# A change to a kernel

A Trainium2 kernel in raw Bass. Each change is traced through the code before it is run; then its result is given, and at the end why.

## The inputs

From the reference program:

~~~python
kernel_name = 'mk_xattn_seq_d1_seqx_r4_d6b856'
~~~

The reference program's inputs, by name, type and shape:

~~~text
x: float32 [16, 256, 320]
ctx_2048: float32 [16, 256, 512]
fside_Bx4x4_0: float32 [16, 4, 4]
L0_xattn_w_q: float32 [320, 320]
L0_xattn_w_k: float32 [512, 320]
L0_xattn_w_v: float32 [512, 320]
L0_xattn_w_k_ip: float32 [512, 320]
L0_xattn_w_v_ip: float32 [512, 320]
L0_xattn_w_out: float32 [320, 320]
L0_xattn_b_out: float32 [320]
~~~

## The kernel

This version passes the check below. Parts that the changes do not touch are left out, as marked.

~~~python
import numpy as np
import concourse.bass as bass
from concourse import mybir
from contextlib import ExitStack
B, S, D, C = 16, 256, 320, 512
H, DH = 20, 16
NIP = 4
KEYS = 256
TEXT = KEYS - 2 * NIP
NSP = KEYS - TEXT
GRID = 16
NEG = -10000.0
PAIRS = H // 2
GB = 2
GROUPS = B // GB
GT = GB * S
QUADS = H // 4
OC = -(-H // 8)
SCALE = DH ** -0.5
P = 128
XC, CC = 3, C // P
OT = S // P
MT_ROWS = [128, 128, 64]
VW = 2 * D
HEAD = 64
MASKS = 1 + NIP
KINDS = 4
MAX_AT = (7, 15)
HALF = PAIRS // 2
SLOTS = 3
TILES = 10
LONE = 15
LAST_HOST = B - 5
def xattn(nc, x, xT, ctxT, ctx_sp, bbox, wq, wk, wv, wk_ip, wv_ip, wo, bias, grid, kaux, vones, out):
    f32, f32r = mybir.dt.float32, mybir.dt.float32r
    ALU = mybir.AluOpType
    ACT = mybir.ActivationFunctionType
    AX = mybir.AxisListType
    q_parts = nc.dram_tensor("q_parts", [2, D, B * S], f32, kind="Internal").ap()
    k_parts = nc.dram_tensor("k_parts", [2, D, B * KEYS], f32, kind="Internal").ap()
    v_rows = nc.dram_tensor("v_rows", [B, 2, P, D], f32, kind="Internal").ap()
    v_sp_rows = nc.dram_tensor("v_sp_rows", [B, NSP, D], f32, kind="Internal").ap()
    aux_rows = nc.dram_tensor("aux_rows", [B, 2 * DH, S], f32, kind="Internal").ap()
    max_rows = nc.dram_tensor("max_rows", [2, 32, S], f32, kind="Internal").ap()
    kaux_rows = nc.dram_tensor("kaux_rows", [2 * DH, KEYS], f32, kind="Internal").ap()
    ctx = ExitStack()
    with ctx:
        def sb(name, shape, dt=f32):
            return ctx.enter_context(nc.sbuf_tensor(name, shape, dt))
        def sem(name):
            return ctx.enter_context(nc.semaphore(name))
# ... lines 52 to 55 left out
        o_turned = sb("o_turned", [P, SLOTS * 2 * S])
# ... lines 57 to 63 left out
        row_buf = sb("row_buf", [P, 2, 2 * 32])
# ... lines 65 to 68 left out
        wk_hl = sb("wk_hl", [P, 2, CC, D], f32r)
        wv_hl = sb("wv_hl", [P, 2, CC, D], f32r)
        qk_out = sb("qk_out", [P, 3, 2, GT], f32r)
        v_out = sb("v_out", [P, 2, D])
        v_stage = sb("v_stage", [P, 2, D])
        text_mask = sb("text_mask", [P, 2 + B])
        boxes = sb("boxes", [B * NIP, 4])
        zeros = sb("zeros", [B, S])
        stack2 = sb("stack2", [P, PAIRS * (S + KEYS)], f32r)
        c_hi = sb("c_hi", [P, CC, GT], f32r)
        c_lo = sb("c_lo", [P, CC, GT], f32r)
        raw = sb("raw", [P, XC * GT])
        sp_ctx_hl = stack2[:, 0:2 * CC * P].rearrange("p (s c n) -> p s c n", s=2, c=CC)
        q_stacks = [q_stack[:, 0, :], q_stack[:, 1, :], stack2[:, 0:PAIRS * S]]
# ... lines 83 to 89 left out
        o_norm_t = o_all[:, at + 2 * OC * S:at + 3 * OC * S].rearrange("p (c j n) -> p c j n", c=OC, n=32)
        def c_raw(g, h):
            cols = o_all[:, at:at + 2 * GT] if g < 2 and h == 1 else raw[:, 0:2 * GT]
            return cols.rearrange("p (c n) -> p c n", c=2)
        def x_raw(g):
            cols = o_all[:, 0:XC * GT] if g < 2 else raw[:, :]
            return cols.rearrange("p (c n) -> p c n", c=XC)
        flat_p = probs[:, :, :].rearrange("p a n -> p (a n)")
        wkip_raw, wvip_raw, wk_raw = (
            flat_p[:, i * CC * D:(i + 1) * CC * D].rearrange("p (c n) -> p c n", c=CC) for i in range(3))
        vsp_out = flat_p[:, 2 * CC * D:2 * CC * D + D]
        wq_raw, wv_raw = (v_cur[:, i, 0:2, :].rearrange("p k n -> p (k n)")[:, 0:n * D].rearrange(
            "p (c n) -> p c n", c=n) for i, n in ((0, XC), (1, CC)))
        sp_raw = o_turned[:, 2 * XC * P:2 * XC * P + CC * P].rearrange("p (c n) -> p c n", c=CC)
        ksp_parts = o_turned[:, 0:2 * XC * P].bitcast(f32r).rearrange("p (s m n) -> p s m n", s=2, m=XC)
        x_res = x_all[:, 0:2 * OT * D].rearrange("p (u t n) -> p u t n", u=2, t=OT)
        parts = x_all[0:B * NIP, :].rearrange("p (k n) -> p k n", k=6)
        grid_sb, inside, box_mask, dummy_mask = parts[:, 0:2, :], parts[:, 2, :], parts[:, 3, :], parts[0:B, 4, :]
        box_sum = text_mask[0:B * NIP, 2:2 + B]
        def bank(name, n):
            return ctx.enter_context(nc.psum_tensor(name, [P, n * 512], f32))
        score_t = bank("score_t", 2)
        score_q = bank("score_q", 4)
        pv = bank("pv", 1)
        pj = bank("pj", 1)
        def double(b):
            return b == 0 or b - 1 > LAST_HOST
        def score_both(b, p):
            if double(b) and p % 2:
                return score_t[:, :] if b == 0 else score_q[:, 1024:2048]
            return score_q[:, 0:1024]
        def score_bank(b, p, e):
            return score_both(b, p)[:, 512 * e:512 * e + 512]
        def key_bank(b, p):
            return score_q[:, 0:1024] if b == B - 1 and p % 2 else score_t[:, :]
        def out_bank(b, t):
            return score_t[:, 0:D] if b == B - 1 and t else pj[:, 0:D]
        def score_pair(b, p):
            return score_both(b, p).rearrange("p (e t n) -> p e t n", e=2, t=2)
        lone_banks = [pj[:, :], pv[:, :], score_t[:, 0:512], score_t[:, 512:1024], score_q[:, 1536:2048]]
        host_banks = [score_q[:, 1024:1536], score_q[:, 1536:2048]]
        def tile_bank(n):
            return lone_banks[n % 5] if n < LONE else host_banks[n % 2]
# ... lines 133 to 135 left out
        ld = {n: sem("loaded_" + n) for n in ("sp", "wkip", "wvip", "wq", "wk", "wv", "small", "boxes")}
# ... lines 137 to 139 left out
        x_high, c_high = sem("x_high"), sem("c_high")
        x_split, c_split = sem("x_split"), sem("c_split")
        x_tail = sem("x_tail")
        tile_ready = sem("tile_ready")
        hi_done, lo_done = sem("hi_done"), sem("lo_done")
        v_evac = sem("v_evac")
        qk_stored = [sem(f"qk_stored{r}") for r in range(3)]
        v_stored = [sem("v_stored0"), sem("v_stored1")]
        ksp_ready, ksp_hi, ksp_lo = sem("ksp_ready"), sem("ksp_hi"), sem("ksp_lo")
        ksp_stored = sem("ksp_stored")
        vsp_ready, vsp_done = sem("vsp_ready"), sem("vsp_done")
        sp_stored = sem("sp_stored")
        preset, mask_step, mask_done = sem("preset"), sem("mask_step"), sem("mask_done")
        covered_ready = sem("covered_ready")
        kaux_stored, kaux_loaded = sem("kaux_stored"), sem("kaux_loaded")
        aux_stored = sem("aux_stored")
        stack_loaded = [sem(f"stack_loaded{w}") for w in range(3)]
        v_loaded, v_spread = sem("v_loaded"), sem("v_spread")
        vsp_loaded = [sem("vsp_loaded0"), sem("vsp_loaded1")]
        xr_loaded = [sem("xr_loaded0"), sem("xr_loaded1")]
        sq_ready, max_done = sem("sq_ready"), sem("max_done")
        rows_turned = sem("rows_turned")
        rows_stored = sem("rows_stored")
        rows_loaded = [sem("rows_loaded0"), sem("rows_loaded1")]
        st_ready, exp_done = sem("st_ready"), sem("exp_done")
        pv_ready, o_evac = sem("pv_ready"), sem("o_evac")
        turned, inv_done, scaled = sem("turned"), sem("inv_done"), sem("scaled")
        biased = sem("biased")
        o_added = sem("o_added")
        o_ready = sem("o_ready")
        out_ready, out_done, out_stored = sem("out_ready"), sem("out_done"), sem("out_stored")
        def need(eng, s, value):
            if not isinstance(value, int) or value > 0:
                eng.wait_ge(s, value)
        def values_of(par, kind, h):
            return v_cur[:, par, kind, 2 * DH * h:2 * DH * (h + 1)]
        def slots(par, kind):
            r = v_cur[:, par, kind, :].rearrange("p (h s n) -> p h s n", h=H, s=2)
            return r[:, :, 0, :], r[:, :, 1, :]
        def q_cols(w, p, e, a, n):
            return q_stacks[w][HEAD * e:HEAD * e + HEAD, p * S + a:p * S + a + n]
        def k_cols(w, p, e, a, n):
            return k_stacks[w][HEAD * e:HEAD * e + HEAD, p * KEYS + a:p * KEYS + a + n]
        def rows_of(stack, kind):
            return stack[kind::KINDS, :].rearrange("p (a n) -> p a n", a=PAIRS).bitcast(f32)
        def turned_blocks(n):
            k = n % SLOTS
            return o_turned[:, k * 2 * S:(k + 1) * 2 * S].rearrange("p (j n) -> p j n", n=32)
        slot = lambda u, p: (PAIRS * u + p) % 4
        def there(b):
            return 0 <= b < B
        def hosted(t):
            return -1 <= t <= LAST_HOST
        def tile_due(t, p):
            if p % 2:
                return None
            n = 5 * (t + 4) + p // 2 - 1
            return n if (hosted(t) if p else hosted(t - 1)) else None
        def tile_freed(eng, n):
            g, j = n // TILES, n % TILES
            if 3 <= j < 7:
                eng.wait_ge(v_evac, 4 * g + j - 2)
            else:
                eng.wait_ge(lo_done, 6 * g + (j if j < 3 else j - 4) + 1)
        block = ctx.enter_context(nc.Block())
        @block.sync
        def _(sp):
            def rows(a):
                return a.rearrange("(c p) n -> p c n", p=P)
            def load_wq():
                sp.dma_start(wq_raw[:, 0:2, :], rows(wq[0:256, :])).then_inc(ld["wq"], 16)
                for at in (0, 64):
                    sp.dma_start(wq_raw[at:at + 64, 2, :], wq[256:320, :]).then_inc(ld["wq"], 16)
            def load_c(g, h):
                if g < 2:
                    need(sp, c_split, 2 * g + h - 1)
                elif h == 0:
                    need(sp, x_tail, g if g > 2 else 0)
                    sp.wait_ge(c_split, 2 * g)
                else:
                    sp.wait_ge(c_split, 2 * g + 1)
                sp.dma_start(c_raw(g, h), rows(ctxT[h * 256:h * 256 + 256, g * GT:(g + 1) * GT]))\
                    .then_inc(c_loaded[h], 16)
            def load_x(g):
                need(sp, x_tail, g)
                if g >= 2:
                    sp.wait_ge(c_split, 2 * g + 2)
                cols = slice(g * GT, (g + 1) * GT)
                sp.dma_start(x_raw(g)[:, 0:2, :], rows(xT[0:256, cols])).then_inc(x_loaded, 16)
                for at in (0, 64):
                    sp.dma_start(x_raw(g)[at:at + 64, 2, :], xT[256:320, cols]).then_inc(x_loaded, 16)
            def store_tile(n):
                g, j = n // TILES, n % TILES
                if 3 <= j < 7:
                    t = j - 3
                    sp.wait_ge(v_evac, 4 * g + t + 1)
                    dst = v_rows.rearrange("b k p n -> (b k) p n")[2 * GB * g + t]
                    sp.dma_start(dst, v_out[:, t % 2, :]).then_inc(v_stored[t % 2], 16)
                else:
                    store_qk(g, j if j < 3 else j - 4)
            def store_qk(g, j):
                m, r, ring = j % 3, MT_ROWS[j % 3], j % 3
                src = qk_out[0:r, ring, :, :].bitcast(f32)
                sp.wait_ge(lo_done, 6 * g + j + 1)
                for s in range(2):
                    if j >= 3:
                        sp.dma_start(q_parts[s, m * P:m * P + r, g * GT:(g + 1) * GT], src[:, s, :])\
                            .then_inc(qk_stored[ring], 16)
                    else:
                        dst = k_parts[s].rearrange("p (b n) -> p b n", n=KEYS)[
                            m * P:m * P + r, g * GB:(g + 1) * GB, 0:TEXT]
                        sp.dma_start(dst, src[:, s].rearrange("p (b n) -> p b n", b=GB)[:, :, 0:TEXT])\
                            .then_inc(qk_stored[ring], 16)
            def store_rows(b, h):
                sp.wait_ge(rows_turned, 2 * b + h + 1)
                sp.dma_start(max_rows[h].rearrange("r (t i n) -> i r t n", t=2, i=4),
                             row_buf[:, h, :].rearrange("p (t n) -> p t n", t=2)).then_inc(rows_stored, 16)
            def load_rows(b, h):
                sp.wait_ge(rows_stored, 16 * (2 * b + h + 1))
                dst = q_stacks[b % 3][2 * DH - 1::2 * DH, h * HALF * S:(h + 1) * HALF * S]
                sp.dma_start(dst.rearrange("p (a n) -> p a n", a=HALF).bitcast(f32),
                             max_rows[h][0:4 * HALF, :].rearrange("(a x) n -> x a n", x=4)).then_inc(rows_loaded[h], 16)
            sp.dma_start(wk_raw, rows(wk)).then_inc(ld["wk"], 16)
            for h in range(2):
                load_c(0, h)
            sp.dma_start(wv_raw, rows(wv)).then_inc(ld["wv"], 16)
            load_x(0)
            sp.dma_start(wq_raw[:, 0:2, :], rows(wq[0:256, :])).then_inc(ld["wq"], 16)
            for at in (0, 64):
                sp.dma_start(wq_raw[at:at + 64, 2, :], wq[256:320, :]).then_inc(ld["wq"], 16)
            sp.dma_start(sp_raw, rows(ctx_sp)).then_inc(ld["sp"], 16)
            sp.dma_start(wkip_raw, rows(wk_ip)).then_inc(ld["wkip"], 16)
            sp.dma_start(wvip_raw, rows(wv_ip)).then_inc(ld["wvip"], 16)
            def load_small():
                sp.dma_start(wo_sb[:, :, :], rows(wo)).then_inc(ld["small"], 16)
                sp.dma_start(bias_sb[:, :], bias.broadcast_to([P, D])).then_inc(ld["small"], 16)
            def load_q(b, j):
                src = q_parts[j // 2, :, b * S:(b + 1) * S].rearrange("(a er) n -> er a n", a=PAIRS)
                sp.dma_start(rows_of(q_stacks[b % 3], j), src).then_inc(stack_loaded[b % 3], 16)
            def load_aux(b):
                sp.dma_start(rows_of(q_stacks[b % 3], KINDS - 1),
                             aux_rows[b].unsqueeze(1).broadcast_to([2 * DH, PAIRS, S])).then_inc(stack_loaded[b % 3], 16)
            def load_k(b, j):
                src = k_parts[j % 2, :, b * KEYS:(b + 1) * KEYS].rearrange("(a er) n -> er a n", a=PAIRS)
                sp.dma_start(rows_of(k_stacks[b % 3], j), src).then_inc(stack_loaded[b % 3], 16)
            def load_stack_k(b):
                for r in range(3):
                    sp.wait_ge(qk_stored[r], 32 * (2 * (b // GB) + 1))
                for j in range(3):
                    load_k(b, j)
            def load_stack_q(b):
                for r in range(3):
                    sp.wait_ge(qk_stored[r], 32 * (2 * (b // GB) + 2))
                for j in range(3):
                    load_q(b, j)
                load_aux(b)
            def load_values(b):
                for r in range(2):
                    sp.wait_ge(v_stored[r], 32 * (b // GB + 1))
                need(sp, v_spread, 2 * b)
                sp.dma_start(v_stage[:, :, :], v_rows[b].rearrange("k p n -> p k n")).then_inc(v_loaded, 16)
                sp.dma_start(slots(b % 2, 2)[0][P - NSP:P], v_sp_rows[b].rearrange("p (h n) -> p h n", h=H))\
                    .then_inc(vsp_loaded[b % 2], 16)
            def load_residual(b):
                sp.dma_start(x_res[:, b % 2, :, :], rows(x[b * S:(b + 1) * S, :])).then_inc(xr_loaded[b % 2], 16)
            def store_out(b):
                sp.wait_ge(out_done, OT * (b + 1))
                sp.dma_start(rows(out[b * S:(b + 1) * S, :]), out_sb[:, :, :]).then_inc(out_stored, 16)
            def lone(first, last):
                for n in range(first, last):
                    store_tile(n)
            lone(0, 5)
            for h in range(2):
                load_c(1, h)
            lone(5, 7)
            load_x(1)
            lone(7, 10)
            sp.wait_ge(ksp_stored, 96)
            load_stack_k(0)
            sp.wait_ge(aux_stored, 96)
            load_stack_q(0)
            lone(10, 12)
            sp.wait_ge(sp_stored, 16)
            load_small()
            lone(12, 14)
            def batch(t):
                host, next_, ahead = hosted(t), there(t + 1), there(t + 2)
                g = (t + 4) // 2
                if t >= 0:
                    load_rows(t, 1)
                if hosted(t - 1) or t == -1:
                    store_tile(5 * (t + 4) - 1)
                if host and t % 2 == 0:
                    load_x(g)
                if host and t % 2 and g + 1 < GROUPS:
                    load_c(g + 1, 0)
                if ahead:
                    need(sp, st_ready, PAIRS * t)
                    load_stack_k(t + 2)
                if next_:
                    need(sp, pv_ready, QUADS * t)
                    load_values(t + 1)
                if there(t - 2):
                    store_out(t - 2)
                if t >= 0:
                    load_residual(t)
                if host:
                    store_tile(5 * (t + 4))
                if ahead:
                    load_stack_q(t + 2)
                if next_:
                    store_rows(t + 1, 0)
                if host:
                    store_tile(5 * (t + 4) + 1)
                if next_:
                    load_rows(t + 1, 0)
                if host and t % 2 and g + 1 < GROUPS:
                    load_c(g + 1, 1)
                if host:
                    store_tile(5 * (t + 4) + 2)
                    store_tile(5 * (t + 4) + 3)
                if next_:
                    store_rows(t + 1, 1)
# ... lines 363 to 371 left out
        def _(pool):
# ... lines 373 to 383 left out
            for e in range(2):
                pool.dma_start(aux_of[:, e, MASKS:DH, :], zeros[:, :].unsqueeze(1).broadcast_to(
                    [B, DH - MASKS, S])).then_inc(aux_stored, 16)
            pool.wait_ge(mask_done, 1)
            for e in range(2):
# ... lines 389 to 391 left out
            for par in range(2):
                pool.memset(slots(par, 0)[1], 1.0).then_inc(preset, 1)
                pool.wait_ge(preset, 5 + 3 * par)
                for kind in (1, 2):
                    pool.tensor_scalar(slots(par, kind)[1], slots(par, 0)[1], text_mask[:, kind - 1:kind], None,
                                       ALU.mult).then_inc(preset, 1)
            pool.wait_ge(ld["wvip"], 16)
            pool.wait_ge(kaux_stored, 16)
            for w in range(3):
                pool.dma_start(rows_of(k_stacks[w], KINDS - 1),
                               kaux_rows.unsqueeze(1).broadcast_to([2 * DH, PAIRS, KEYS])).then_inc(kaux_loaded, 16)
            for m, r in enumerate(MT_ROWS):
                pool.wait_ge(ksp_lo, m + 1)
                for s in range(2):
                    pool.dma_start(k_parts[s, m * P:m * P + r, :].rearrange("p (b n) -> p b n", b=B)[:, :, TEXT:KEYS],
                                   ksp_parts[0:r, s, m, :].rearrange("p (b n) -> p b n", b=B).bitcast(f32))\
                        .then_inc(ksp_stored, 16)
            pool.wait_ge(vsp_done, 1)
            pool.dma_start(v_sp_rows.rearrange("b p n -> (b p) n"), vsp_out[:, :]).then_inc(sp_stored, 16)
            def spread_values(b):
                pool.wait_ge(v_loaded, 16 * (b + 1))
                need(pool, pv_ready, QUADS * (b - 1))
                for kind in range(2):
                    pool.tensor_copy(slots(b % 2, kind)[0], v_stage[:, kind, :].rearrange("p (h n) -> p h n", h=H))\
                        .then_inc(v_spread, 1)
            def split_c(g, h):
                cc = slice(2 * h, 2 * h + 2)
                pool.wait_ge(c_high, 2 * g + h + 1)
                pool.tensor_tensor(c_lo[:, cc, :], c_raw(g, h), c_hi[:, cc, :].bitcast(f32),
                                   ALU.subtract).then_inc(c_split, 1)
            def normalise(b):
                u = b % 2
                pool.wait_ge(xr_loaded[u], 8 * (b - u) + 16)
                pool.tensor_tensor(x_res[:, u, :, :], x_res[:, u, :, :],
                                   bias_sb[:, :].unsqueeze(1).broadcast_to([P, OT, D]), ALU.add).then_inc(biased, 1)
                for k in range(QUADS):
                    n = QUADS * b + k
                    out = turned_blocks(n)[:, :, 0:DH]
                    if hosted(b) and b % 2 and (b + 4) // 2 + 1 < GROUPS and k in SPLIT_C_LO:
                        split_c((b + 4) // 2 + 1, SPLIT_C_LO[k])
                    if k == 2 and b + 1 < B:
                        spread_values(b + 1)
                    pool.wait_ge(inv_done, n + 1)
                    pool.tensor_tensor(out, out, inv_cols[:, n % SLOTS, :].unsqueeze(2).broadcast_to(
                        [P, 2 * S // 32, DH]), ALU.mult).then_inc(scaled, 1)
                    pool.wait_ge(scaled, n + 1)
                    need(pool, o_ready, OC * (b - 1) + k // 2 + 1)
                    half = (k % 2) * DH
                    pool.tensor_tensor(o_norm_t[:, k // 2, :, half:half + DH], out[:, 0:S // 32, :],
                                       out[:, S // 32:, :], ALU.add).then_inc(o_added, 1)
            spread_values(0)
            for h in range(2):
                split_c(2, h)
            pool.wait_ge(ld["small"], 32)
            for b in range(B):
                normalise(b)
        @block.scalar
        def _(act):
            def high(dst, src, loaded, value):
                act.wait_ge(loaded, value)
                nc.scalar.activation(dst, src, ACT.Copy).then_inc(w_high, 1)
            def split_c(g, h):
                if h == 0:
                    need(act, tile_ready, TILES * (g - 1) + 7)
                act.wait_ge(c_loaded[h], 16 * (g + 1))
                nc.scalar.activation(c_hi[:, 2 * h:2 * h + 2, :], c_raw(g, h), ACT.Copy).then_inc(c_high, 1)
            def split_x(g):
                act.wait_ge(x_loaded, 48 * (g + 1))
                need(act, tile_ready, TILES * g)
                nc.scalar.activation(x_hi[:, :, :], x_raw(g), ACT.Copy).then_inc(x_high, 1)
            def tile(n):
                g, j = n // TILES, n % TILES
                act.wait_ge(tile_ready, n + 1)
                if 3 <= j < 7:
                    t = j - 3
                    need(act, v_stored[t % 2], 16 * (2 * g + t // 2))
                    out, src = v_out[:, t % 2, :], tile_bank(n)[:, 0:D]
                    if t % 2:
                        nc.scalar.activation(out, src, ACT.Copy, scale=text_mask[:, 0:1]).then_inc(v_evac, 1)
                    else:
                        nc.scalar.activation(out, src, ACT.Copy).then_inc(v_evac, 1)
                else:
                    j = j if j < 3 else j - 4
                    r = MT_ROWS[j % 3]
                    need(act, qk_stored[j % 3], 32 * (2 * g + j // 3))
                    nc.scalar.activation(qk_out[0:r, j % 3, 0, :], tile_bank(n)[0:r, :], ACT.Copy).then_inc(hi_done, 1)
            high(wk_hl[:, 0], wk_raw, ld["wk"], 16)
            for h in range(2):
                split_c(0, h)
            tile(0)
            split_x(0)
            high(wv_hl[:, 0], wv_raw, ld["wv"], 16)
# ... lines 484 to 491 left out
            for m, r in enumerate(MT_ROWS):
                act.wait_ge(ksp_ready, m + 1)
                nc.scalar.activation(ksp_parts[0:r, 0, m, :], ksp_out[m][0:r, :], ACT.Copy).then_inc(ksp_hi, 1)
            act.wait_ge(vsp_ready, 1)
            nc.scalar.activation(vsp_out, vsp_psum, ACT.Copy).then_inc(vsp_done, 1)
            for n in range(5, 7):
                tile(n)
            for h in range(2):
                split_c(1, h)
            for n in range(7, 10):
                tile(n)
            tile(10)
            split_x(1)
            for n in range(11, 14):
                tile(n)
            def evacuate(b, k):
                n = QUADS * b + k
                act.wait_ge(pv_ready, n + 1)
                need(act, turned, n + 1 - SLOTS)
                nc.scalar.activation(o_raw[:, n % SLOTS, :], pv[:, :], ACT.Copy).then_inc(o_evac, 1)
            def batch(t):
                g = (t + 4) // 2
                for p in range(PAIRS):
                    if there(t):
                        act.wait_ge(st_ready, PAIRS * t + p + 1)
                        if p % 2 == 0:
                            need(act, pv_ready, QUADS * t + (p - 4) // 2 + 1)
                        nc.scalar.activation(probs[:, slot(t % 2, p), :], key_bank(t, p), ACT.Exp, scale=SCALE)\
                            .then_inc(exp_done, 1)
                    n = tile_due(t, p) if t >= 0 or p else LONE - 1
                    if n is not None:
                        tile(n)
                    for k, off in EVACUATE.get(p, ()):
                        if there(t + off):
                            evacuate(t + off, k)
                    if hosted(t) and t % 2 and g + 1 < GROUPS and p in SPLIT_C_HI:
                        split_c(g + 1, SPLIT_C_HI[p])
                    if hosted(t) and t % 2 == 0 and p == SPLIT_X_HI:
                        split_x(g)
            batch(-1)
            act.wait_ge(sp_stored, 16)
            for t in range(B + 1):
                batch(t)
        @block.vector
        def _(dve):
            steps = [0]
            def then(ins):
                steps[0] += 1
                ins.then_inc(mask_step, 1)
                dve.wait_ge(mask_step, steps[0])
            def box_masks():
                dve.wait_ge(ld["boxes"], 48)
                gx, gy = grid_sb[:, 0, :], grid_sb[:, 1, :]
                side = lambda c: boxes[:, c:c + 1]
# ... lines 546 to 550 left out
            def dummy_masks():
                dve.wait_ge(covered_ready, 1)
                nc.vector.tensor_scalar(dummy_mask, covered, 1.0, NEG / SCALE, ALU.min, ALU.mult)\
                    .then_inc(mask_done, 1)
            n_low = [0]
            def low(dst, raw, hi):
                n_low[0] += 1
                dve.wait_ge(w_high, n_low[0])
                nc.vector.tensor_tensor(dst, raw, hi.bitcast(f32), ALU.subtract).then_inc(w_low, 1)
            def split_c(g, h):
                cc = slice(2 * h, 2 * h + 2)
                dve.wait_ge(c_high, 2 * g + h + 1)
                nc.vector.tensor_tensor(c_lo[:, cc, :], c_raw(g, h), c_hi[:, cc, :].bitcast(f32),
                                        ALU.subtract).then_inc(c_split, 1)
            def split_x(g):
                dve.wait_ge(x_high, g + 1)
                nc.vector.tensor_tensor(x_lo[:, :, :], x_raw(g)[:, 0:2, :], x_hi[:, 0:2, :].bitcast(f32),
                                        ALU.subtract).then_inc(x_split, 1)
                nc.vector.tensor_tensor(x_hi[64:128, 2, :], x_raw(g)[64:128, 2, :],
                                        x_hi[64:128, 2, :].bitcast(f32), ALU.subtract).then_inc(x_tail, 1)
            def tile(n):
                g, j = n // TILES, n % TILES
                if 3 <= j < 7:
                    return
                j = j if j < 3 else j - 4
                r = MT_ROWS[j % 3]
                dve.wait_ge(hi_done, 6 * g + j + 1)
                nc.vector.tensor_tensor(qk_out[0:r, j % 3, 1, :], tile_bank(n)[0:r, :],
                                        qk_out[0:r, j % 3, 0, :].bitcast(f32), ALU.subtract)\
                    .then_inc(lo_done, 1)
            def maxima(b, p):
                h, at = p // HALF, 4 * (p % HALF)
                if at == 0:
                    need(dve, rows_turned, 2 * b + h - 1)
                dve.wait_ge(sq_ready, PAIRS * b + p + 1)
                both = score_pair(b, p)
                nc.vector.tensor_reduce(out=max_cols[:, h, :, at:at + 4:2].rearrange("p t e -> p e t"),
                                        in_=both[:, :, :, 0:TEXT], op=ALU.max, axis=AX.X, negate=True)
                nc.vector.tensor_reduce(out=max_cols[:, h, :, at + 1:at + 4:2].rearrange("p t e -> p e t"),
                                        in_=both[:, :, :, TEXT:KEYS], op=ALU.max, axis=AX.X, negate=True)\
                    .then_inc(max_done, 1)
            def turn(b, h):
                dve.wait_ge(max_done, PAIRS * b + HALF * (h + 1))
                need(dve, rows_stored, 16 * (2 * b + h - 1))
                nc.vector.transpose(row_buf[:, h, :].rearrange("p (t n) -> p t n", t=2),
                                    max_cols[:, h, :, :].bitcast(f32)).then_inc(rows_turned, 1)
            low(wk_hl[:, 1], wk_raw, wk_hl[:, 0])
            for h in range(2):
                split_c(0, h)
            box_masks()
# ... lines 601 to 608 left out
            low(wkip_hl[:, 1], wkip_raw, wkip_hl[:, 0])
            low(wvip_hl[:, 1], wvip_raw, wvip_hl[:, 0])
            for m, r in enumerate(MT_ROWS):
                dve.wait_ge(ksp_hi, m + 1)
                nc.vector.tensor_tensor(ksp_parts[0:r, 1, m, :], ksp_out[m][0:r, :],
                                        ksp_parts[0:r, 0, m, :].bitcast(f32), ALU.subtract).then_inc(ksp_lo, 1)
            for h in range(2):
                split_c(1, h)
            for n in range(7, 10):
                tile(n)
            tile(10)
            split_x(1)
            tile(11)
            tile(12)
            dve.wait_ge(preset, 4)
            def invert(b, k):
                n = QUADS * b + k
                dve.wait_ge(o_evac, n + 1)
                need(dve, o_added, n + 1 - SLOTS)
                nc.vector.transpose(turned_blocks(n), o_raw[:, n % SLOTS, :].rearrange("p (j n) -> p j n", n=32))\
                    .then_inc(turned, 1)
                dve.wait_ge(turned, n + 1)
                nc.vector.reciprocal(inv_cols[:, n % SLOTS, :], turned_blocks(n)[:, :, DH]).then_inc(inv_done, 1)
            def turn_back(b, c):
                dve.wait_ge(o_added, QUADS * b + min(2 * c + 2, QUADS))
                if c == 0:
                    need(dve, out_ready, OT * (b - 1))
                nc.vector.transpose(o_norm[:, b % 2, c, :].rearrange("p (j n) -> p j n", n=32),
                                    o_norm_t[:, c, :, :]).then_inc(o_ready, 1)
            def finish(b, t):
                dve.wait_ge(out_ready, OT * b + t + 1)
                if t == 0:
                    need(dve, out_stored, 16 * b)
                    dve.wait_ge(biased, b + 1)
                nc.vector.tensor_tensor(out_sb[:, t, :], out_bank(b, t), x_res[:, b % 2, t, :], ALU.add)\
                    .then_inc(out_done, 1)
            def batch(t):
                g = (t + 4) // 2
                for p in range(PAIRS):
                    if there(t + 1):
                        maxima(t + 1, p)
                    n = tile_due(t, p) if t >= 0 or p else None
                    if n is not None:
                        tile(n)
                    for c, off in TURN_BACK.get(p, ()):
                        if there(t + off):
                            turn_back(t + off, c)
                    for k, off in INVERT.get(p, ()):
                        if there(t + off):
                            invert(t + off, k)
                    for m, off in FINISH.get(p, ()):
                        if there(t + off):
                            finish(t + off, m)
                    if hosted(t) and t % 2 == 0 and p == SPLIT_X_LO:
                        split_x(g)
                    if p % HALF == HALF - 1 and there(t + 1):
                        turn(t + 1, p // HALF)
            for t in range(-1, B + 1):
                batch(t)
            finish(B - 1, OT - 1)
        @block.tensor
        def _(pe):
            mm = nc.tensor.matmul
            def three(out, w_hi, w_lo, x_hi_, x_lo_, start, stop):
                mm(out, w_hi, x_hi_, start=start, stop=False)
                mm(out, w_lo, x_hi_, start=False, stop=False)
                return mm(out, w_hi, x_lo_, start=False, stop=stop)
            def k_tile(g, m, out):
                r, cols = MT_ROWS[m], slice(m * P, m * P + MT_ROWS[m])
                for c in range(CC):
                    if m == 0 and c % 2 == 0:
                        pe.wait_ge(c_split, 2 * g + c // 2 + 1)
                    last = three(out[0:r, :], wk_hl[:, 0, c, cols], wk_hl[:, 1, c, cols], c_hi[:, c, :],
                                 c_lo[:, c, :], c == 0, c == CC - 1)
                last.then_inc(tile_ready, 1)
            def v_tile(g, t, out):
                keys = slice(t * P, t * P + P)
                for c in range(CC):
                    last = three(out[:, 0:D], c_hi[:, c, keys], c_lo[:, c, keys],
                                 wv_hl[:, 0, c, :], wv_hl[:, 1, c, :], c == 0, c == CC - 1)
                last.then_inc(tile_ready, 1)
            def q_tile(g, m, out):
                r, cols = MT_ROWS[m], slice(m * P, m * P + MT_ROWS[m])
                for c in range(2):
                    three(out[0:r, :], wq_hi[:, c, cols], wq_lo[:, c, cols], x_hi[:, c, :], x_lo[:, c, :],
                          c == 0, False)
                mm(out[0:r, :], wq_hi[:, 2, cols], x_hi[:, 2, :], start=False, stop=False)
                mm(out[0:r, :], wq_lo[:, 2, cols], x_hi[:, 2, :], start=False, stop=True)\
                    .then_inc(tile_ready, 1)
# ... lines 698 to 718 left out
            def tile(n):
                g, j = n // TILES, n % TILES
                if g < 1 and j in (0, 3, 7):
                    pe.wait_ge(w_low, {0: 1, 3: 2, 7: 3}[j])
                if j == 7:
                    pe.wait_ge(x_tail, g + 1)
                if n < LONE:
                    if n >= 5:
                        tile_freed(pe, n - 5)
                else:
                    tile_freed(pe, n - (1 if n == LONE else 2))
                out = tile_bank(n)
                if j < 3:
                    k_tile(g, j, out)
                elif j < 7:
                    v_tile(g, j - 3, out)
                else:
                    q_tile(g, j - 7, out)
# ... lines 737 to 779 left out
            def values(b, k):
# ... lines 781 to 786 left out
                for kind in range(3):
                    tile = min(kind, 1)
                    for t in range(4):
                        a = (t % 2) * 2 * S + tile * S
                        at = S if kind == 2 else 0
                        last = mm(pv[32 * t:32 * t + 32, at:at + S], values_of(u, kind, 4 * k + t),
                                  probs[:, slot(u, 2 * k + t // 2), a:a + S],
                                  start=kind != 1, stop=kind != 0)
                last.then_inc(pv_ready, 1)
            def project_out(b, t, c):
                if t == 0:
                    pe.wait_ge(o_ready, OC * b + c + 1)
                if c == 0:
                    need(pe, out_done, OT * b + (t if b < B - 1 else 0))
                last = mm(out_bank(b, t), o_norm[:, b % 2, c, t * P:t * P + P], wo_sb[:, c, :],
                          start=c == 0, stop=c == OC - 1)
                if c == OC - 1:
                    last.then_inc(out_ready, 1)
            def batch(t):
                if t == 0:
                    pe.wait_ge(ld["small"], 32)
                    for back in range(1, 6):
                        tile_freed(pe, LONE - back)
                    pe.wait_ge(preset, 10)
                for p in range(PAIRS):
                    if there(t):
                        key_scores(t, p)
                    if there(t + 1):
                        query_scores(t + 1, p)
                    for k, off in VALUES.get(p, ()):
                        if there(t + off):
                            values(t + off, k)
                    for m, k in (OUT if t < B else LAST_OUT).get(p, ()):
                        if there(t - 1):
                            project_out(t - 1, m, k)
                    if hosted(t) and p % 2:
                        tile(5 * (t + 4) + p // 2)
            for t in range(-1, B + 1):
                batch(t)
VALUES = {p: [((p - 2) // 2, 0)] for p in range(2, PAIRS, 2)}
VALUES[0] = [(QUADS - 1, -1)]
EVACUATE = {2: [(0, 0)], 4: [(1, 0)], 6: [(2, 0)], 8: [(3, 0)], 0: [(4, -1)]}
INVERT = {3: [(0, 0)], 5: [(1, 0)], 7: [(2, 0)], 9: [(3, 0)], 1: [(4, -1)]}
TURN_BACK = {8: [(0, 0)], 2: [(1, -1)], 4: [(2, -1)]}
OUT = {3: [(0, 0), (0, 1)], 5: [(0, 2)], 7: [(1, 0), (1, 1)], 9: [(1, 2)]}
LAST_OUT = {3: [(0, 0), (1, 0), (0, 1), (1, 1)], 5: [(0, 2), (1, 2)]}
FINISH = {6: [(0, -1)], 0: [(1, -2)]}
SPLIT_C_HI, SPLIT_C_LO = {5: 0, 8: 1}, {2: 0, 3: 1}
SPLIT_X_HI, SPLIT_X_LO = 3, 4
_INS = ["x", "xT", "ctxT", "ctx_sp", "bbox", "wq", "wk", "wv", "wk_ip", "wv_ip", "wo", "bias",
        "grid", "kaux", "vones"]
def kernel(x, ctx_2048, fside_Bx4x4_0, L0_xattn_w_q, L0_xattn_w_k, L0_xattn_w_v, L0_xattn_w_k_ip,
           L0_xattn_w_v_ip, L0_xattn_w_out, L0_xattn_b_out):
    import numpy as _np
# ... lines 841 to 876 left out
    args = [nc.dram_tensor("in_" + n, arrays[n].shape, _mybir.dt.from_np(arrays[n].dtype),
                           kind="ExternalInput").ap() for n in _INS]
    args.append(nc.dram_tensor("out", (B * S, D), _mybir.dt.float32, kind="ExternalOutput").ap())
# ... lines 880 to 883 left out
~~~

## The check

Each version is built for the chip and then run in the instruction-level simulator with its race detector on. The run must end, and the outputs must be finite and agree with the reference within bounds. A version can fail by a data race, a semaphore race, a deadlock, NaN or inf, wrong values, a read of memory that it has not written, or a refusal by the build. The simulator fills memory that was never written with NaN and refuses most reads of bytes that still belong to an earlier tile.

## Change 1, to the kernel above

~~~diff
--- before.py
+++ after.py
@@ -73,7 +73,7 @@
         v_stage = sb("v_stage", [P, 2, D])
         text_mask = sb("text_mask", [P, 2 + B])
         boxes = sb("boxes", [B * NIP, 4])
-        zeros = sb("zeros", [B, S])
+        ksp_parts = sb("ksp_parts", [P, 2, XC, P], f32r)
         stack2 = sb("stack2", [P, PAIRS * (S + KEYS)], f32r)
         c_hi = sb("c_hi", [P, CC, GT], f32r)
         c_lo = sb("c_lo", [P, CC, GT], f32r)
@@ -101,10 +101,10 @@
         wq_raw, wv_raw = (v_cur[:, i, 0:2, :].rearrange("p k n -> p (k n)")[:, 0:n * D].rearrange(
             "p (c n) -> p c n", c=n) for i, n in ((0, XC), (1, CC)))
         sp_raw = o_turned[:, 2 * XC * P:2 * XC * P + CC * P].rearrange("p (c n) -> p c n", c=CC)
-        ksp_parts = o_turned[:, 0:2 * XC * P].bitcast(f32r).rearrange("p (s m n) -> p s m n", s=2, m=XC)
         x_res = x_all[:, 0:2 * OT * D].rearrange("p (u t n) -> p u t n", u=2, t=OT)
         parts = x_all[0:B * NIP, :].rearrange("p (k n) -> p k n", k=6)
         grid_sb, inside, box_mask, dummy_mask = parts[:, 0:2, :], parts[:, 2, :], parts[:, 3, :], parts[0:B, 4, :]
+        zeros = parts[0:B, 5, :]
         box_sum = text_mask[0:B * NIP, 2:2 + B]
         def bank(name, n):
             return ctx.enter_context(nc.psum_tensor(name, [P, n * 512], f32))
@@ -146,7 +146,7 @@
         qk_stored = [sem(f"qk_stored{r}") for r in range(3)]
         v_stored = [sem("v_stored0"), sem("v_stored1")]
         ksp_ready, ksp_hi, ksp_lo = sem("ksp_ready"), sem("ksp_hi"), sem("ksp_lo")
-        ksp_stored = sem("ksp_stored")
+        k_filled = sem("k_filled")
         vsp_ready, vsp_done = sem("vsp_ready"), sem("vsp_done")
         sp_stored = sem("sp_stored")
         preset, mask_step, mask_done = sem("preset"), sem("mask_step"), sem("mask_done")
@@ -159,7 +159,7 @@
         xr_loaded = [sem("xr_loaded0"), sem("xr_loaded1")]
         sq_ready, max_done = sem("sq_ready"), sem("max_done")
         rows_turned = sem("rows_turned")
-        rows_stored = sem("rows_stored")
+        rows_stored, first_stored = sem("rows_stored"), sem("first_stored")
         rows_loaded = [sem("rows_loaded0"), sem("rows_loaded1")]
         st_ready, exp_done = sem("st_ready"), sem("exp_done")
         pv_ready, o_evac = sem("pv_ready"), sem("o_evac")
@@ -168,6 +168,8 @@
         o_added = sem("o_added")
         o_ready = sem("o_ready")
         out_ready, out_done, out_stored = sem("out_ready"), sem("out_done"), sem("out_stored")
+        def columns(row, j):
+            return row if j >= 3 else row.rearrange("p (b n) -> p b n", b=GB)[:, :, 0:TEXT]
         def need(eng, s, value):
             if not isinstance(value, int) or value > 0:
                 eng.wait_ge(s, value)
@@ -240,22 +242,20 @@
             def store_qk(g, j):
                 m, r, ring = j % 3, MT_ROWS[j % 3], j % 3
                 src = qk_out[0:r, ring, :, :].bitcast(f32)
-                sp.wait_ge(lo_done, 6 * g + j + 1)
+                if j >= 3:
+                    sp.wait_ge(lo_done, 6 * g + j + 1)
+                else:
+                    sp.wait_ge(k_filled, 3 * g + j + 1)
                 for s in range(2):
-                    if j >= 3:
-                        sp.dma_start(q_parts[s, m * P:m * P + r, g * GT:(g + 1) * GT], src[:, s, :])\
-                            .then_inc(qk_stored[ring], 16)
-                    else:
-                        dst = k_parts[s].rearrange("p (b n) -> p b n", n=KEYS)[
-                            m * P:m * P + r, g * GB:(g + 1) * GB, 0:TEXT]
-                        sp.dma_start(dst, src[:, s].rearrange("p (b n) -> p b n", b=GB)[:, :, 0:TEXT])\
-                            .then_inc(qk_stored[ring], 16)
+                    parts = q_parts if j >= 3 else k_parts
+                    sp.dma_start(parts[s, m * P:m * P + r, g * GT:(g + 1) * GT], src[:, s, :])\
+                        .then_inc(qk_stored[ring], 16)
             def store_rows(b, h):
                 sp.wait_ge(rows_turned, 2 * b + h + 1)
                 sp.dma_start(max_rows[h].rearrange("r (t i n) -> i r t n", t=2, i=4),
                              row_buf[:, h, :].rearrange("p (t n) -> p t n", t=2)).then_inc(rows_stored, 16)
             def load_rows(b, h):
-                sp.wait_ge(rows_stored, 16 * (2 * b + h + 1))
+                sp.wait_ge(rows_stored, 16 * (2 * b + h))
                 dst = q_stacks[b % 3][2 * DH - 1::2 * DH, h * HALF * S:(h + 1) * HALF * S]
                 sp.dma_start(dst.rearrange("p (a n) -> p a n", a=HALF).bitcast(f32),
                              max_rows[h][0:4 * HALF, :].rearrange("(a x) n -> x a n", x=4)).then_inc(rows_loaded[h], 16)
@@ -308,20 +308,18 @@
             def lone(first, last):
                 for n in range(first, last):
                     store_tile(n)
-            lone(0, 5)
+            lone(3, 5)
             for h in range(2):
                 load_c(1, h)
+            lone(0, 3)
             lone(5, 7)
-            load_x(1)
+            load_stack_k(0)
             lone(7, 10)
-            sp.wait_ge(ksp_stored, 96)
-            load_stack_k(0)
             sp.wait_ge(aux_stored, 96)
             load_stack_q(0)
-            lone(10, 12)
+            load_x(1)
+            lone(10, 14)
             sp.wait_ge(sp_stored, 16)
-            load_small()
-            lone(12, 14)
             def batch(t):
                 host, next_, ahead = hosted(t), there(t + 1), there(t + 2)
                 g = (t + 4) // 2
@@ -331,11 +329,13 @@
                     store_tile(5 * (t + 4) - 1)
                 if host and t % 2 == 0:
                     load_x(g)
-                if host and t % 2 and g + 1 < GROUPS:
+                if host and t > 0 and t % 2 and g + 1 < GROUPS:
                     load_c(g + 1, 0)
                 if ahead:
                     need(sp, st_ready, PAIRS * t)
                     load_stack_k(t + 2)
+                if t == -1:
+                    load_c(g + 1, 0)
                 if next_:
                     need(sp, pv_ready, QUADS * t)
                     load_values(t + 1)
@@ -343,15 +343,17 @@
                     store_out(t - 2)
                 if t >= 0:
                     load_residual(t)
+                if t == 0:
+                    load_small()
                 if host:
                     store_tile(5 * (t + 4))
                 if ahead:
                     load_stack_q(t + 2)
-                if next_:
+                if next_ and t >= 0:
                     store_rows(t + 1, 0)
                 if host:
                     store_tile(5 * (t + 4) + 1)
-                if next_:
+                if next_ and t >= 0:
                     load_rows(t + 1, 0)
                 if host and t % 2 and g + 1 < GROUPS:
                     load_c(g + 1, 1)
@@ -400,12 +402,6 @@
             for w in range(3):
                 pool.dma_start(rows_of(k_stacks[w], KINDS - 1),
                                kaux_rows.unsqueeze(1).broadcast_to([2 * DH, PAIRS, KEYS])).then_inc(kaux_loaded, 16)
-            for m, r in enumerate(MT_ROWS):
-                pool.wait_ge(ksp_lo, m + 1)
-                for s in range(2):
-                    pool.dma_start(k_parts[s, m * P:m * P + r, :].rearrange("p (b n) -> p b n", b=B)[:, :, TEXT:KEYS],
-                                   ksp_parts[0:r, s, m, :].rearrange("p (b n) -> p b n", b=B).bitcast(f32))\
-                        .then_inc(ksp_stored, 16)
             pool.wait_ge(vsp_done, 1)
             pool.dma_start(v_sp_rows.rearrange("b p n -> (b p) n"), vsp_out[:, :]).then_inc(sp_stored, 16)
             def spread_values(b):
@@ -414,11 +410,6 @@
                 for kind in range(2):
                     pool.tensor_copy(slots(b % 2, kind)[0], v_stage[:, kind, :].rearrange("p (h n) -> p h n", h=H))\
                         .then_inc(v_spread, 1)
-            def split_c(g, h):
-                cc = slice(2 * h, 2 * h + 2)
-                pool.wait_ge(c_high, 2 * g + h + 1)
-                pool.tensor_tensor(c_lo[:, cc, :], c_raw(g, h), c_hi[:, cc, :].bitcast(f32),
-                                   ALU.subtract).then_inc(c_split, 1)
             def normalise(b):
                 u = b % 2
                 pool.wait_ge(xr_loaded[u], 8 * (b - u) + 16)
@@ -427,8 +418,6 @@
                 for k in range(QUADS):
                     n = QUADS * b + k
                     out = turned_blocks(n)[:, :, 0:DH]
-                    if hosted(b) and b % 2 and (b + 4) // 2 + 1 < GROUPS and k in SPLIT_C_LO:
-                        split_c((b + 4) // 2 + 1, SPLIT_C_LO[k])
                     if k == 2 and b + 1 < B:
                         spread_values(b + 1)
                     pool.wait_ge(inv_done, n + 1)
@@ -440,8 +429,6 @@
                     pool.tensor_tensor(o_norm_t[:, k // 2, :, half:half + DH], out[:, 0:S // 32, :],
                                        out[:, S // 32:, :], ALU.add).then_inc(o_added, 1)
             spread_values(0)
-            for h in range(2):
-                split_c(2, h)
             pool.wait_ge(ld["small"], 32)
             for b in range(B):
                 normalise(b)
@@ -474,7 +461,8 @@
                     j = j if j < 3 else j - 4
                     r = MT_ROWS[j % 3]
                     need(act, qk_stored[j % 3], 32 * (2 * g + j // 3))
-                    nc.scalar.activation(qk_out[0:r, j % 3, 0, :], tile_bank(n)[0:r, :], ACT.Copy).then_inc(hi_done, 1)
+                    nc.scalar.activation(columns(qk_out[0:r, j % 3, 0, :], j), columns(tile_bank(n)[0:r, :], j),
+                                         ACT.Copy).then_inc(hi_done, 1)
             high(wk_hl[:, 0], wk_raw, ld["wk"], 16)
             for h in range(2):
                 split_c(0, h)
@@ -500,10 +488,18 @@
                 split_c(1, h)
             for n in range(7, 10):
                 tile(n)
-            tile(10)
+            for n in range(10, 14):
+                tile(n)
             split_x(1)
-            for n in range(11, 14):
-                tile(n)
+            def store_first_rows():
+                act.wait_ge(rows_turned, 1)
+                act.dma_start(max_rows[0].rearrange("r (t i n) -> i r t n", t=2, i=4),
+                              row_buf[:, 0, :].rearrange("p (t n) -> p t n", t=2)).then_inc(first_stored, 16)
+            def load_first_rows():
+                act.wait_ge(first_stored, 16)
+                dst = q_stacks[0][2 * DH - 1::2 * DH, 0:HALF * S]
+                act.dma_start(dst.rearrange("p (a n) -> p a n", a=HALF).bitcast(f32),
+                              max_rows[0][0:4 * HALF, :].rearrange("(a x) n -> x a n", x=4)).then_inc(rows_loaded[0], 16)
             def evacuate(b, k):
                 n = QUADS * b + k
                 act.wait_ge(pv_ready, n + 1)
@@ -528,6 +524,10 @@
                         split_c(g + 1, SPLIT_C_HI[p])
                     if hosted(t) and t % 2 == 0 and p == SPLIT_X_HI:
                         split_x(g)
+                    if t == -1 and p == 6:
+                        store_first_rows()
+                    if t == -1 and p == 8:
+                        load_first_rows()
             batch(-1)
             act.wait_ge(sp_stored, 16)
             for t in range(B + 1):
@@ -575,9 +575,17 @@
                 j = j if j < 3 else j - 4
                 r = MT_ROWS[j % 3]
                 dve.wait_ge(hi_done, 6 * g + j + 1)
-                nc.vector.tensor_tensor(qk_out[0:r, j % 3, 1, :], tile_bank(n)[0:r, :],
-                                        qk_out[0:r, j % 3, 0, :].bitcast(f32), ALU.subtract)\
+                nc.vector.tensor_tensor(columns(qk_out[0:r, j % 3, 1, :], j), columns(tile_bank(n)[0:r, :], j),
+                                        columns(qk_out[0:r, j % 3, 0, :], j).bitcast(f32), ALU.subtract)\
                     .then_inc(lo_done, 1)
+                if j < 3 and g:
+                    fill(g, j)
+            def fill(g, m):
+                r, w = MT_ROWS[m], GB * NSP
+                nc.vector.tensor_copy(
+                    qk_out[0:r, m, :, :].rearrange("p s (b n) -> p s b n", b=GB)[:, :, :, TEXT:KEYS],
+                    ksp_parts[0:r, :, m, g * w:(g + 1) * w].rearrange("p s (b n) -> p s b n", b=GB))\
+                    .then_inc(k_filled, 1)
             def maxima(b, p):
                 h, at = p // HALF, 4 * (p % HALF)
                 if at == 0:
@@ -591,7 +599,9 @@
                     .then_inc(max_done, 1)
             def turn(b, h):
                 dve.wait_ge(max_done, PAIRS * b + HALF * (h + 1))
-                need(dve, rows_stored, 16 * (2 * b + h - 1))
+                if b == 1 and h == 0:
+                    dve.wait_ge(first_stored, 16)
+                need(dve, rows_stored, 16 * (2 * b + h - 2))
                 nc.vector.transpose(row_buf[:, h, :].rearrange("p (t n) -> p t n", t=2),
                                     max_cols[:, h, :, :].bitcast(f32)).then_inc(rows_turned, 1)
             low(wk_hl[:, 1], wk_raw, wk_hl[:, 0])
@@ -612,14 +622,15 @@
                 dve.wait_ge(ksp_hi, m + 1)
                 nc.vector.tensor_tensor(ksp_parts[0:r, 1, m, :], ksp_out[m][0:r, :],
                                         ksp_parts[0:r, 0, m, :].bitcast(f32), ALU.subtract).then_inc(ksp_lo, 1)
+                dve.wait_ge(ksp_lo, m + 1)
+                fill(0, m)
             for h in range(2):
                 split_c(1, h)
             for n in range(7, 10):
                 tile(n)
-            tile(10)
+            for n in range(10, 13):
+                tile(n)
             split_x(1)
-            tile(11)
-            tile(12)
             dve.wait_ge(preset, 4)
             def invert(b, k):
                 n = QUADS * b + k
@@ -659,6 +670,8 @@
                     for m, off in FINISH.get(p, ()):
                         if there(t + off):
                             finish(t + off, m)
+                    if hosted(t) and t % 2 and g + 1 < GROUPS and p in SPLIT_C_LO:
+                        split_c(g + 1, SPLIT_C_LO[p])
                     if hosted(t) and t % 2 == 0 and p == SPLIT_X_LO:
                         split_x(g)
                     if p % HALF == HALF - 1 and there(t + 1):
@@ -678,8 +691,8 @@
                 for c in range(CC):
                     if m == 0 and c % 2 == 0:
                         pe.wait_ge(c_split, 2 * g + c // 2 + 1)
-                    last = three(out[0:r, :], wk_hl[:, 0, c, cols], wk_hl[:, 1, c, cols], c_hi[:, c, :],
-                                 c_lo[:, c, :], c == 0, c == CC - 1)
+                    last = three(columns(out[0:r, :], m), wk_hl[:, 0, c, cols], wk_hl[:, 1, c, cols],
+                                 columns(c_hi[:, c, :], m), columns(c_lo[:, c, :], m), c == 0, c == CC - 1)
                 last.then_inc(tile_ready, 1)
             def v_tile(g, t, out):
                 keys = slice(t * P, t * P + P)
@@ -803,8 +816,9 @@
                 if c == OC - 1:
                     last.then_inc(out_ready, 1)
             def batch(t):
+                if t == 1:
+                    pe.wait_ge(ld["small"], 32)
                 if t == 0:
-                    pe.wait_ge(ld["small"], 32)
                     for back in range(1, 6):
                         tile_freed(pe, LONE - back)
                     pe.wait_ge(preset, 10)
@@ -831,7 +845,7 @@
 OUT = {3: [(0, 0), (0, 1)], 5: [(0, 2)], 7: [(1, 0), (1, 1)], 9: [(1, 2)]}
 LAST_OUT = {3: [(0, 0), (1, 0), (0, 1), (1, 1)], 5: [(0, 2), (1, 2)]}
 FINISH = {6: [(0, -1)], 0: [(1, -2)]}
-SPLIT_C_HI, SPLIT_C_LO = {5: 0, 8: 1}, {2: 0, 3: 1}
+SPLIT_C_HI, SPLIT_C_LO = {5: 0, 8: 1}, {6: 0, 9: 1}
 SPLIT_X_HI, SPLIT_X_LO = 3, 4
 _INS = ["x", "xT", "ctxT", "ctx_sp", "bbox", "wq", "wk", "wv", "wk_ip", "wv_ip", "wo", "bias",
         "grid", "kaux", "vones"]
~~~

### Trace

1. Hunks in order.
 - `zeros` buffer out, `ksp_parts` `[P, 2, XC, P]` f32r in. The `o_turned` view goes, and `zeros` becomes `parts[0:B, 5, :]`.
 - `ksp_stored` becomes `k_filled`; `first_stored` is new; helper `columns` is new.
 - `store_qk` waits on `k_filled` for k tiles and stores full rows. `load_rows` counts one store fewer.
 - SP prologue reordered: `load_stack_k(0)` earlier, `load_x(1)` later, `load_small` moved to t=0, `load_c(2,0)` after `load_stack_k(1)`. First row store/load leaves SP.
 - Pool loses the `ksp_parts` stores and `split_c`.
 - ScalarE: text columns only, `split_x(1)` after tile 13, first-row DMAs at p=6 and p=8 of t=-1.
 - VectorE: `fill`, new `turn` waits, `split_c` at p=6 and p=9.
 - TensorE: k tiles use text columns; the `small` wait moves to t=1.

2. Space and views. `ksp_parts` takes 2*3*128*4 = 3072 bytes per partition; `zeros` gave back 1024. Growth is 2048 bytes; other buffers are left out, so no total can be formed. For `parts`, k=6 with 256-wide slots gives 1536 columns. Slot 5 is columns 1280 to 1535, and `x_res` ends at 2*2*320 = 1280. Printed names use slots 0 to 4 only. `box_masks` is partly left out and is not guessed at. The local `parts` inside `store_qk` is its own name.

3. Are all bytes of a k tile written before the store? The matmul writes 2*248 = 496 columns of a 512-column bank. ScalarE and VectorE read the same `columns(...)` of it, so the unwritten PSUM columns are never read. `fill` writes `[..., TEXT:KEYS]` for both s. The source slice is 16 wide (`w = GB * NSP`), viewed as 2 by 8, and g=7 ends at 128. The destination is 2 by 2 by 8 per partition; shapes match. All operands are SBUF, and VectorE may read and write them.

4. `k_filled` counts. `fill(0, m)` makes 1, 2, 3; g=1 makes 4, 5, 6; g=7 ends at 24. The wait `3 * g + j + 1` matches. Does dropping `lo_done` lose the low half? For g>0, `fill` follows the subtraction on VectorE directly. For g=0, the calls for tiles 0 to 2 lie in lines 601-608, ahead of the `ksp` loop. VectorE is strict FIFO per the Trainium skill, and the fill carries the later increment. The high half was covered by VectorE's `hi_done` wait.

5. Can `fill` overwrite a ring slot still being stored? For g=1, m=0, ScalarE first waits `qk_stored[0]` at 64 (tiles 0 and 7), then `hi_done` releases VectorE, so the previous DMA has landed. For g=0 there is no earlier store. The q tile 7 waits for 32, hence for tile 0's full-row store. `fill` reads `ksp_parts` after `dve.wait_ge(ksp_lo, m + 1)`, so the same-engine read-after-write hazard the Trainium skill warns of is closed by a semaphore; `ksp_hi` was waited for too.

6. Prologue cycle? SP stores 3 and 4, then `load_c(1,h)` needs `c_split` 1 and 2, both early. `lone(0,3)` needs `k_filled` 1 to 3, hence ScalarE's `ksp_hi`, which precedes ScalarE tile 5. Tile 5 needs `v_stored[0]` 16, from tile 3, already issued. Tile 7 needs the store of tile 0, already passed. `load_stack_k(0)` needs 32 on each ring. `load_x(1)` needs `x_tail` 1. ScalarE reaches `split_x(1)` after tile 13, while TensorE first needs `x_tail` 2 at tile 17. No cycle in the printed lines.

7. Does the earlier `load_stack_k(0)` land on live bytes? The Pool already writes rows of all three `k_stacks` after only `wvip` and `kaux_stored`. The printed alias `sp_ctx_hl` lies in the first 1024 columns of `stack2`, within the query part. The `k_stacks` definition is left out. The new chain still follows `ksp_lo`, through `k_filled` and `qk_stored`.

8. Removed `ksp_stored` wait: NSP columns now travel in the k store itself, so `load_stack_k`'s `qk_stored` at 32*(2*(b//2)+1) covers them: 32 for b=0, 96 for b=2, 480 for b=15. Pool keeps `vsp_done` before the `v_sp_rows` store, and no longer touches `ksp_parts`.

9. First rows. `turn(0,0)` raises `rows_turned` to 1; ScalarE stores, waits `first_stored` 16, then loads. Does the load collide with `load_aux(0)` on row 31? `rows_turned` follows `max_done` 5, hence TensorE's score reads of the stack for pairs 0 to 4; the load touches just those columns. The `stack_loaded` wait belongs to `query_scores`, left out and unchanged.

10. Row counts. Store (0,1) makes 16, (1,0) makes 32. `load_rows(0,1)` waits 16; (1,0) waits 32; (15,1) waits 496. `turn(1,0)` waits `first_stored`; `turn(1,1)` waits 16, store (0,1); `turn(2,0)` waits 32, store (1,0). Could a later store fill a partial count? SP issues each store only after the previous load's wait, so no. `rows_loaded[0]` still gains one 16 per b. Overwriting `max_rows[0]` by store (1,0) needs `rows_turned` 3, which follows scores that TensorE issues after key scores of b=0; that wait's text is left out, and the dependence is unchanged from SP's own load.

11. `split_c` on VectorE, t=-1. `load_c(2,0)` needs `c_split` 4. ScalarE p=5 needs `tile_ready` 17, so tile 16, which TensorE runs at p=3. VectorE p=6 waits for ScalarE's tile 17 (p=6, after p=5), then makes `c_split` 5. SP's `load_c(2,1)` follows; ScalarE p=8 does tile 18 first, then its split; VectorE p=9 makes 6. For t=1 the numbers are 27, 7 and 8, and evacuation 3 precedes the p=8 split, so `invert` at p=9 does not close a loop. For t=11, g+1 = 8 is excluded. Overwriting `c_lo` is safe: `c_high` follows the `tile_ready` wait, hence the readers of the old group.

12. `load_small` at t=0: SP still waits `sp_stored` first. Before it, `load_values(1)` needs `v_spread` 2, from `spread_values(0)`, which precedes Pool's `small` wait. `load_x(2)` needs `c_split` 6, made at t=-1. `project_out` first runs at t=1, after TensorE's wait for 32. Closed.

13. Weighing. No fault was found. The riskiest new access is the full-row store of a k tile, where the last eight columns of each batch come from `fill`; `sp.wait_ge(k_filled, 3 * g + j + 1)` closes it. The residual risks are the left-out SBUF total and `parts` slot 5 in unseen lines. The forecast is a pass.

Verdict before the run: it passes the check (chance of passing: 82 in 100).

### Result

The version passed the check.

## Why change 1 passed

A near version failed with a semaphore race:

~~~text
SemaphoreRace: SP (I-159) increments semaphore 153:rows_stored from 16 to 32 and is not ordered after Activation (I-1454)'s wait for it >= 16, which can be met by Activation (I-1447) (incremented it to 16) and also by this update: on hardware the wait may pass after either.
~~~

From that version to this one:

~~~diff
--- before.py
+++ after.py
@@ -160,5 +160,5 @@
         sq_ready, max_done = sem("sq_ready"), sem("max_done")
         rows_turned = sem("rows_turned")
-        rows_stored = sem("rows_stored")
+        rows_stored, first_stored = sem("rows_stored"), sem("first_stored")
         rows_loaded = [sem("rows_loaded0"), sem("rows_loaded1")]
         st_ready, exp_done = sem("st_ready"), sem("exp_done")
@@ -256,5 +256,5 @@
                              row_buf[:, h, :].rearrange("p (t n) -> p t n", t=2)).then_inc(rows_stored, 16)
             def load_rows(b, h):
-                sp.wait_ge(rows_stored, 16 * (2 * b + h + 1))
+                sp.wait_ge(rows_stored, 16 * (2 * b + h))
                 dst = q_stacks[b % 3][2 * DH - 1::2 * DH, h * HALF * S:(h + 1) * HALF * S]
                 sp.dma_start(dst.rearrange("p (a n) -> p a n", a=HALF).bitcast(f32),
@@ -495,7 +495,7 @@
                 act.wait_ge(rows_turned, 1)
                 act.dma_start(max_rows[0].rearrange("r (t i n) -> i r t n", t=2, i=4),
-                              row_buf[:, 0, :].rearrange("p (t n) -> p t n", t=2)).then_inc(rows_stored, 16)
+                              row_buf[:, 0, :].rearrange("p (t n) -> p t n", t=2)).then_inc(first_stored, 16)
             def load_first_rows():
-                act.wait_ge(rows_stored, 16)
+                act.wait_ge(first_stored, 16)
                 dst = q_stacks[0][2 * DH - 1::2 * DH, 0:HALF * S]
                 act.dma_start(dst.rearrange("p (a n) -> p a n", a=HALF).bitcast(f32),
@@ -600,5 +600,7 @@
             def turn(b, h):
                 dve.wait_ge(max_done, PAIRS * b + HALF * (h + 1))
-                need(dve, rows_stored, 16 * (2 * b + h - 1))
+                if b == 1 and h == 0:
+                    dve.wait_ge(first_stored, 16)
+                need(dve, rows_stored, 16 * (2 * b + h - 2))
                 nc.vector.transpose(row_buf[:, h, :].rearrange("p (t n) -> p t n", t=2),
                                     max_cols[:, h, :, :].bitcast(f32)).then_inc(rows_turned, 1)
~~~

The place most easily broken is the first row of maxima, whose store and load move from the SP queue to ScalarE's. In the near version ScalarE's store and SP's first store both raised `rows_stored`. ScalarE waited for 16 in `load_first_rows`, while SP's `store_rows(0, 1)` waits only on `rows_turned` 2, so nothing ordered SP's increment after that wait, or after the increment by ScalarE's store that the wait counted. The message says this: the wait for 16 "can be met by Activation (I-1447)", which took it to 16, "and also by this update" from SP I-159. Had SP's store counted first, the load could have read `max_rows[0]` before its own store landed.

Here the store ends in `.then_inc(first_stored, 16)` and the load begins with `act.wait_ge(first_stored, 16)`; nothing else raises that semaphore. `rows_stored` is then raised by SP alone, and each count falls by one store: `16 * (2 * b + h)` in `load_rows`, `16 * (2 * b + h - 2)` in `turn`. Since `turn(1, 0)` now asks for 0 there, `dve.wait_ge(first_stored, 16)` guards `row_buf` half 0. On SP, every `load_rows` waits for the preceding store's full count before the next store is issued.

The deciding rule, that an increment which a wait for a DMA's increment did not count must be ordered after that wait or after the increments it counted, is the one that the message reports as broken; the Trainium skill supports it with one semaphore per in-flight DMA.

On a chip. No chip run of this version is shown, and a pass in the simulator leaves that open.

The trace in hindsight. The forecast was right. Steps 9 and 10 decided it: ScalarE's wait on `first_stored`, the recount of the `load_rows` waits to 16, 32 and 496, and "SP issues each store only after the previous load's wait". Step 9 did not say that a shared `rows_stored` would race, though its separate semaphore is what removes that. In step 7 the word "only" is too strong, since the printed Pool code also waits for `mask_done` and `preset` before those writes. Steps 2 (space, slot 5 in `box_masks`), 4 (the first calls of tiles 0 to 2), 7 (`k_stacks`), 9 (`query_scores`) and 10 (key scores) rested partly on left-out lines; the pass settles those doubts for the build and the simulator.

To carry over. When a DMA moves to another issuing queue but keeps its semaphore, check whether the old queue's increments can meet the new queue's wait; with a separate semaphore, recount every wait on the old one and find the wait that falls to zero.
